# A change to a kernel

A Trainium2 kernel in raw Bass. Each change is traced through the code before it is run; then its result is given, and at the end why.

## The inputs

From the reference program:

~~~python
kernel_name = 'mk_gnn_ffn_d4_gnn_r32_202eb6'
~~~

The reference program's inputs, by name, type and shape:

~~~text
x: float32 [3125, 256]
src: int32 [50000]
dst: int32 [50000]
L0_gnn_W: float32 [256, 256]
L0_gnn_att_src: float32 [4, 64]
L0_gnn_att_dst: float32 [4, 64]
L0_gnn_bias: float32 [256]
L0_ffn_router_w: float32 [8, 256]
L0_ffn_w1: float32 [8, 256, 256]
L0_ffn_b1: float32 [8, 256]
L0_ffn_w2: float32 [8, 256, 256]
L0_ffn_b2: float32 [8, 256]
L1_gnn_W1: float32 [256, 256]
L1_gnn_a1_src: float32 [4, 64]
L1_gnn_a1_dst: float32 [4, 64]
L1_gnn_W2: float32 [256, 256]
L1_gnn_a2_src: float32 [1, 256]
L1_gnn_a2_dst: float32 [1, 256]
L1_ffn_U_i: float32 [256, 256]
L1_ffn_V_i: float32 [256, 256]
L1_ffn_b_i: float32 [256]
L1_ffn_U_f: float32 [256, 256]
L1_ffn_V_f: float32 [256, 256]
L1_ffn_b_f: float32 [256]
L1_ffn_U_c: float32 [256, 256]
L1_ffn_V_c: float32 [256, 256]
L1_ffn_b_c: float32 [256]
L1_ffn_U_o: float32 [256, 256]
L1_ffn_V_o: float32 [256, 256]
L1_ffn_b_o: float32 [256]
L2_gnn_W1: float32 [256, 256]
L2_gnn_b1: float32 [256]
L2_gnn_W2: float32 [256, 256]
L2_gnn_b2: float32 [256]
L2_gnn_W3: float32 [256, 256]
L2_gnn_b3: float32 [256]
L2_ffn_Wr: float32 [256, 8]
L2_ffn_br: float32 [8]
L2_ffn_ln_g: float32 [8, 256]
L2_ffn_ln_b: float32 [8, 256]
L2_ffn_W1: float32 [8, 256, 1024]
L2_ffn_b1: float32 [8, 1024]
L2_ffn_W2: float32 [8, 1024, 256]
L2_ffn_b2: float32 [8, 256]
L3_gnn_W: float32 [256, 256]
L3_ffn_Wg: float32 [256, 8]
L3_ffn_bg: float32 [8]
L3_ffn_W1: float32 [8, 256, 512]
L3_ffn_b1: float32 [8, 512]
L3_ffn_W2: float32 [8, 512, 256]
L3_ffn_b2: float32 [8, 256]
~~~

## The kernel

This version passes the check below. Parts that the changes do not touch are left out, as marked.

~~~python
import concourse.bass as bass
from concourse import mybir
from contextlib import ExitStack, contextmanager
N, E, D = 3125, 50000, 256
P, T = 125, 25
HUGE = 1.0e30
CAP = 3.0e38
TOL = 2.0 ** -18
EPS = 1e-5
W, FOLD, ROWE = 17, 782, 3070
SLOTS = 56
ROWS, LINE, LIST = 4 * W, 32 * 5, 96 * 5
GROUPS = [range(4 * g, min(4 * g + 4, T)) for g in range(7)]
PAIRS = [range(t, min(t + 2, T)) for t in range(0, T, 2)]
# ... lines 15 to 18 left out
class Sig:
    def __init__(self, sem):
        self.sem, self.count, self.base = sem, 0, 0
    def by(self, k=1, times=1):
        self.count += k * times
        return self.sem, k
    def at(self, n):
        return self.sem, self.base + n
    def now(self):
        return self.sem, self.count
class Bodies:
    def __init__(self, block):
        self.block, self.given = block, set()
# ... lines 32 to 42 left out
    def sync(self, fn):
        return self.body("sync", self.block.sync, fn)
# ... lines 45 to 49 left out
class Core:
    def __init__(self, nc, a):
        self.nc, self.a = nc, a
        self.signals, self.spare, self.tensors, self.way = {}, {}, 0, "main"
    def sig(self, name, kind=""):
        key = self.way + kind, name
        if key not in self.signals:
            spare = self.spare.setdefault(self.way + kind, [])
            self.signals[key] = spare.pop() if spare else Sig(self.nc.alloc_semaphore(f"{self.way}{kind}_{name}"))
# ... lines 59 to 67 stand in the diff
    def softs(self, name, n):
        return [self.sig(f"{name}{i}", "_soft") for i in range(n)]
# ... lines 70 to 77 left out
    def sb(self, ctx, shape, dt=f32):
        self.tensors += 1
        return ctx.enter_context(self.nc.sbuf_tensor(f"sb{self.tensors}", shape, dt))
# ... lines 81 to 84 left out
def two_starts(e, out, src, sig):
    for lo, hi in ((0, 112), (112, P)):
        e.dma_start(out[lo:hi], src[lo:hi]).then_inc(*sig.by(16))
# ... lines 88 to 91 left out
class LayerNorm:
    def __init__(self, k, ctx, src, dst, tag="ln", loaded=None):
        self.loaded = loaded
        self.src, self.dst, self.k = src, dst, k
        self.st, self.mv, self.rs = k.sb(ctx, [P, T, 6]), k.sb(ctx, [P, T, 2]), k.sb(ctx, [P, T, 2])
        self.both, self.apart = k.sb(ctx, [P, T, 2]), k.sb(ctx, [P, T])
        self.stats, self.root, self.normed = k.sig(tag + "_stats"), k.sig(tag + "_root"), k.sig(tag + "_normed")
# ... lines 99 to 128 left out
    def scalar(self, e):
        e.wait_ge(*self.stats.at(5))
        e.activation(self.rs[:, :, 0], self.mv[:, :, 1], ACT.Sqrt, scale=1.0 / D,
                     bias=self.k.epsc[0:P, :]).then_inc(*self.root.by())
    def scalar_rows(self, e):
        e.wait_ge(*self.stats.at(8))
        for t in range(T):
            e.activation(self.dst[:, t, :], self.src[:, t, :], ACT.Identity, scale=self.rs[:, t, 1:2],
                         bias=self.rs[:, t, 0:1]).then_inc(*self.normed.by())
# ... lines 138 to 151 left out
    def __init__(self, k, src, XT, normed=None, banks=8):
        self.k, self.src, self.XT, self.normed, self.banks = k, src, XT, normed, banks
        self.full = k.sig("xt_full")
        self.out = [k.sig("xt_low"), k.sig("xt_high")]
# ... lines 156 to 191 left out
    def __init__(self, k, turned, w, loaded):
        self.k, self.turned, self.w, self.loaded = k, turned, w, loaded
        self.full = k.sig("rows_full")
        self.out = [k.sig("rows_even"), k.sig("rows_odd")]
# ... lines 196 to 202 left out
        for i, ts in enumerate(PAIRS):
# ... lines 204 to 234 left out
        self.over = [k.sb(c, [P, 400]) for _ in range(3)]
# ... lines 236 to 242 left out
        self.part, self.flags = k.sb(c, [128, 1]), k.sb(c, [1, 2])
        self.pad, self.bad, self.full = k.sb(c, [8, 1095]), k.sb(c, [P, 2]), k.sb(c, [1, T])
# ... lines 245 to 248 left out
        self.floats, self.lasts, self.rows_set, self.counted, self.tallied, self.summed, self.placed, self.vs = (
            k.sig(s) for s in ("dst_floats", "lasts_spread", "rows_set", "begins_counted", "edges_tallied",
                               "edges_summed", "begins_placed", "vstep"))
        self.found_in = k.softs("found_in", 5)
    def sync(self, e):
        dst = self.k.a["dst"]
        e.dma_start(self.de[:, :], dst.rearrange("(p c) -> p c", p=P)).then_inc(*self.dst_in.by(16))
        e.dma_start(self.se[:, :], self.k.a["src"].rearrange("(p c) -> p c", p=P)).then_inc(*self.src_in.by(16))
# ... lines 257 to 307 left out
        vs, rec, sf, over = self.vs, self.rec, self.sf, self.over
# ... lines 309 to 345 left out
        vs, over = self.vs, self.over
# ... lines 347 to 396 left out
        self.k, self.odd, self.id16, self.last = k, odd, id16, T - 3 + odd
# ... lines 398 to 506 left out
    def sync(self, e, t):
        m = self.order(t)
        e.wait_ge(*self.neg_made.at(m + 1))
        two_starts(e, self.k.NEG[t], self.mask[:, :], self.neg_out)
        e.wait_ge(*self.cols_out.at(7 * (m + 1)))
        two_starts(e, self.k.ADJ16[t], self.cols[:, :, :].rearrange("p t i -> p (t i)"), self.adj_out)
# ... lines 513 to 515 left out
class InverseRoots:
    def __init__(self, k, ctx):
        self.k, self.tmp = k, k.sb(ctx, [P, T, 3])
        self.vs, self.summed, self.rooted = k.sig("root_step"), k.sig("deg_ready"), k.sig("deg_rooted")
# ... lines 520 to 534 left out
class Heads:
    def __init__(self, k, ctx, turned, WT, WN, AB, H, C, HA, SD):
        self.k, self.turned, self.H, self.C, self.HA, self.SD = k, turned, H, C, HA, SD
        self.inputs = (WT, WN, AB)
# ... lines 539 to 544 stand in the diff
    def sync(self, e):
        for t, ap, s in zip((self.wn[:, :, :], self.ab[:, :, :], self.w[:, :, 0:D]),
                            (self.inputs[1], self.inputs[2], self.inputs[0]),
                            (self.wn_in, self.ab_in, self.w_in)):
            e.dma_start(t, ap.rearrange("(k p) n -> p k n", p=128)).then_inc(*s.by(16))
    def ones(self):
        return self.HA[:, :, 0:self.terms].rearrange("p t (h c) -> p t h c", c=self.C + 1)
    def gpsimd(self, e):
        e.memset(self.ones()[:, :, :, self.C:self.C + 1], 1.0).then_inc(*self.ones_set.by())
# ... lines 554 to 562 left out
    def scalar_first(self, e):
        e.wait_ge(*self.wa_full.at(1))
        src = self.k.PS[:, 7, 0:128].rearrange("p (x n) -> p x n", x=2)[:, :, 0:2 * self.H]
        e.activation(self.w[:, :, D:self.n], src, ACT.Copy).then_inc(*self.wa_out.by())
    def banks(self, i):
        return (6 + 2 * i) % 8
    def tensor(self, e, ahead=None):
        k = self.k
        e.wait_ge(*self.w_in.at(16))
        for i, ts in enumerate(PAIRS):
# ... lines 573 to 583 left out
            m.then_inc(*self.full.by())
# ... lines 585 to 587 left out
        for i, ts in enumerate(PAIRS):
# ... lines 589 to 599 left out
class ToTable:
    def __init__(self, k, heads):
        self.k, self.heads, self.out = k, heads, k.sig("table_out")
    def sync(self, e):
        h = self.heads
        rows = self.k.HR.rearrange("(t p) c -> p t c", p=P)
        for i0, i1 in ((0, 4), (4, 7), (7, 10), (10, 12), (12, 13)):
            t0, t1 = 2 * i0, min(2 * i1, T)
            e.wait_ge(*h.out.at(i1))
            two_starts(e, rows[:, t0:t1, :], h.HA[:, t0:t1, 0:h.terms + h.H], self.out)
# ... lines 610 to 614 left out
        ioP, part = k.sb(ctx, [128, P], bf16), k.sb(ctx, [128, T])
# ... lines 616 to 628 left out
        terms, part9 = k.sb(ctx, [128, W, 9]), k.sb(ctx, [P, 9])
# ... lines 630 to 1063 left out
class CloseFirst:
    def __init__(self, k, ctx, bias):
        self.k, self.bias = k, bias
        self.rec, self.o, self.o2 = (k.sb(ctx, [P, 4, n]) for n in (1, 64, 64))
    def signals(self, k):
        self.vs, self.o_made, self.low_made, self.low_exp = (
            k.sig(s) for s in ("vstep", "o_made", "low_made", "low_exp"))
# ... lines 1071 to 1081 left out
    def scalar(self, e, b):
        e.wait_ge(*self.o_made.at(b + 1))
        e.activation(self.o2[:, :, :], self.o[:, :, :], ACT.Relu, scale=-1.0).then_inc(*self.low_made.by())
        e.wait_ge(*self.low_made.now())
        e.activation(self.o2[:, :, :], self.o2[:, :, :], ACT.Exp, scale=-1.0).then_inc(*self.low_exp.by())
# ... lines 1087 to 1093 left out
class CloseSecond:
    def __init__(self, k, ctx, H1):
        self.H1, self.rec = H1, k.sb(ctx, [P, 4, 1])
    def signals(self, k):
        self.vs = k.sig("vstep")
# ... lines 1099 to 1112 left out
SETS = [range(0, 6), range(6, 12), range(12, 18), range(18, 25)]
class Counts:
    SLOTS = [0, 6, 0, 6]
    def __init__(self, k, ctx):
        self.k, self.flat = k, k.sb(ctx, [P, 13 * N + 1], f16)
        self.ADS = self.flat[:, 0:13 * N].rearrange("p (n c) -> p n c", c=N)
# ... lines 1119 to 1131 stand in the diff
        self.k = k
        flat = H1[:, :, :].rearrange("p t d -> p (t d)")
        self.SR, self.R1 = flat[:, 0:N], flat[:, N:2 * N]
        self.M, self.c1, self.c2, self.s2, self.s8 = (k.sb(ctx, [P, T]) for _ in range(5))
        self.negs = [k.sb(ctx, [P, N], bf16) for _ in range(3)]
    def beside(self, heads, turned):
        self.heads, self.turned = heads, turned
        self.signals()
    def signals(self):
        k = self.k
        self.neg_in, self.neg_used = k.sigs("neg_in", 3), k.sig("neg_used")
        self.source_full, self.source_out = k.sig("source_rows_full"), k.sig("source_rows_out")
        self.vs, self.own_set = k.sig("ahead_step"), k.sig("own_terms_set")
        self.own_full, self.own_out = k.sig("own_rows_full"), k.sig("own_rows_out")
    def sync(self, e, bs):
        for b in bs:
            if b >= 3:
                e.wait_ge(*self.neg_used.at(b - 2))
            two_starts(e, self.negs[b % 3][:, :], self.k.NEG[b], self.neg_in[b % 3])
# ... lines 1151 to 1153 left out
        for g, ts in enumerate(GROUPS):
# ... lines 1155 to 1163 left out
        for g, ts in enumerate(GROUPS):
# ... lines 1165 to 1168 left out
    def scalar_own(self, e):
        heads = self.heads
        e.wait_ge(*heads.out.at(13))
# ... lines 1172 to 1175 left out
        for g, ts in enumerate(GROUPS):
# ... lines 1177 to 1181 left out
        for g, ts in enumerate(GROUPS):
# ... lines 1183 to 1192 left out
    def vector_terms(self, e, x, seen, SD, vs, done):
        lo, hi = SETS[x][0], SETS[x][-1] + 1
# ... lines 1195 to 1203 left out
    def vector(self, e, SD):
# ... lines 1205 to 1207 left out
        e.wait_ge(*self.heads.terms_out.at(1))
        self.vector_terms(e, 0, len(self.FIRST), SD, self.vs, None)
def dense_attention(k, counts, ahead, HA, SD, H1):
    nc = k.nc
    with ExitStack() as ctx:
        ahead.signals()
        R1, c2, s2, s8, held = ahead.R1, ahead.c2, ahead.s2, ahead.s8, len(SETS[0])
# ... lines 1215 to 1219 left out
        ads_in, vs, max_set = k.sigs("ads_in", 2), k.sig("vstep"), k.sig("max_set")
# ... lines 1221 to 1225 left out
        with k.block() as block:
            @block.sync
            def _(e):
                def load_masks(bs):
                    for b in bs:
                        if b >= held + 3:
# ... lines 1232 to 1245 stand in the diff
                    x, ts = halves[q]
                    if q % 2 == 0 and x > 0:
# ... lines 1248 to 1269 left out
            def _(e):
                def read_half(q):
                    x, ts = halves[q]
                    lo, n = 4 * P * (q % 2), len(ts) * P
                    e.wait_ge(*half_full.at(q + 1))
                    e.activation(R2[x % 2][:, lo:lo + n], k.bank(7, n, P), ACT.Copy).then_inc(*half_read.by())
                for u in range(len(units) + 3):
                    if u < len(units):
                        x, j = units[u]
                        lo, n = span(x)
# ... lines 1280 to 1288 left out
                        e.activation(work[u % 7][:, 0:n], R1[:, lo:lo + n], ACT.Relu,
                                     bias=s8[:, j:j + 1]).then_inc(*relued.by())
                    if u >= 3:
                        x, j = units[u - 3]
                        lo, n = span(x)
# ... lines 1294 to 1297 left out
            def _(e):
# ... lines 1299 to 1309 left out
                for u in range(len(units) + 3):
                    if u < len(units):
                        x, j = units[u]
                        lo, n = span(x)
# ... lines 1314 to 1530 left out
    for value, way in ((0, "listed"), (1, "unlisted")):
# ... lines 1532 to 1536 left out
    counts = {s: s.count for spare in k.spare.values() for s in spare}
# ... lines 1538 to 1622 left out
def gat_stage(k, bias, src, WT, WN, AB, H, C, HA, SD, counts=None, ahead=None):
    first = bias is not None
    nc, a = k.nc, k.a
    with ExitStack() as c:
        XT = k.sb(c, [128, 2, N])
        norm = None
        if src is None:
            XN = k.sb(c, [P, T, D])
# ... lines 1631 to 1633 left out
        turned = Transposed(k, src, XT, norm.normed if norm else None)
        heads = Heads(k, c, turned, a[WT], a[WN], a[AB], H, C, HA, SD)
# ... lines 1636 to 1639 left out
        with k.block() as block:
            @block.sync
            def _(e):
                if first:
                    edges.sync(e)
                heads.sync(e)
# ... lines 1646 to 1654 stand in the diff
                        two_starts(e, k.X[:, t:t + 5, :], rows[:, t:t + 5, :], x_in[t // 5])
                    edges.sync_next(e)
                    e.dma_start(bias[:, :], broadcast_row(a["L0_gnn_bias"], P)).then_inc(*bias_in.by(16))
# ... lines 1658 to 1666 left out
            def _(e):
                heads.gpsimd(e)
                if first:
                    edges.gpsimd(e)
                    e.wait_ge(*norm.normed.at(T))
                    e.tensor_tensor(k.X[:, :, :], k.X[:, :, :], src[:, :, :], ALU.add)
            @block.tensor
            def _(e):
# ... lines 1675 to 1687 left out
                if first:
                    e.wait_ge(*heads.out.at(13))
# ... lines 1690 to 1720 left out
def recurrence(k, HS, XN):
    nc = k.nc
    with ExitStack() as ctx:
        XG = k.sb(ctx, [128, L, 6, NC])
        V = k.sb(ctx, [128, 2, 6, 128])
# ... lines 1726 to 1743 left out
    def __init__(self, k, ctx, XG, HS, V):
        self.k, self.XG, self.HS, self.V = k, XG, HS, V
        self.H = [k.sb(ctx, [128, 2, NC + 1]) for _ in range(2)]
        self.C = [k.sb(ctx, [128, 2, NC + 1]) for _ in range(2)]
        self.Cs, self.Gt = k.sb(ctx, [128, 2, NC]), k.sb(ctx, [128, 6, NC])
        self.t1, self.t2, self.t3 = (k.sb(ctx, [128, 2, NC]) for _ in range(3))
        self.df, self.ft, self.go_on = k.sb(ctx, [128, 4]), k.sb(ctx, [1, 2]), k.sb(ctx, [1, 1], i32)
# ... lines 1751 to 1888 left out
        XT = k.sb(c, [128, 2, N])
# ... lines 1890 to 1893 left out
        turned = Transposed(k, XN, XT, norm.normed)
        u_in, v_in, b_in = k.sig("u_in"), k.sig("v_in"), k.sig("b_in")
        full, biased = k.sig("gate_full"), [k.sig("gate_biased_even"), k.sig("gate_biased_odd")]
        items = [(g, m6) for g in range(7) for m6 in range(6)]
# ... lines 1898 to 1950 left out
        ordered, full, added = k.sig("ordered"), k.sig("order_full"), k.sig("order_added")
# ... lines 1952 to 1979 left out
class Convolution:
    RING = 9
    GROUPS = [range(t, min(t + 4, T)) for t in range(0, T, 4)]
    JOINT = [range(0, 2), range(2, 6), range(6, 10), range(10, 13)]
    SLOT = [3, 4] + [i + 5 for i in range(2, 13)]
    def __init__(self, k, ctx, XN, weights, biases, dis, loops, HS=None, room=None):
        self.k, self.weights, self.biases, self.dis, self.loops = k, weights, biases, dis, loops
        self.layers = n = len(weights)
        self.XN, self.HS = XN, HS
        self.hi, self.lo = ([k.sb(ctx, [P, T, D], f16)] for _ in range(2))
# ... lines 1990 to 2002 left out
        self.bias = [k.sb(ctx, [128, D]) for _ in biases]
# ... lines 2004 to 2013 left out
        self.st, self.mv, self.rs = k.sb(ctx, [P, T, 6]), k.sb(ctx, [P, T, 2]), k.sb(ctx, [P, T, 2])
# ... lines 2015 to 2138 left out
        ts = self.GROUPS[g]
# ... lines 2140 to 2233 left out
    def scalar_root(self, e, g):
        t0, t1 = self.tiles(g)
        e.wait_ge(*self.joined.at(5 * g + 4))
        e.activation(self.rs[:, t0:t1, 0], self.mv[:, t0:t1, 1], ACT.Sqrt, scale=1.0 / D,
                     bias=self.k.epsc[0:P, :]).then_inc(*self.rooted.by())
# ... lines 2239 to 2259 left out
        e.activation(y, y, ACT.Relu, bias=self.columns[:, n, h:h + 1]).then_inc(*self.yt_out.by())
    def scalar_rows(self, e, u):
        n, t, r = u // T, u % T, u - T
        e.wait_ge(*self.multiplied.at(r + 1))
        if t == 0:
            e.wait_ge(*self.scale_made.at(n))
        e.activation(self.hi[n % 2][:, t, :], self.k.PS[0:P, 4 + u % 2, 0:D], ACT.Copy,
                     scale=self.there[n % 2][:, t:t + 1]).then_inc(*self.hi_out.by())
# ... lines 2268 to 2347 left out
        firsts, ends = [self.SLOT[g[0]] for g in self.JOINT], [g[-1] + 1 for g in self.JOINT]
# ... lines 2349 to 2423 left out
        ts = self.GROUPS[g]
# ... lines 2425 to 2477 left out
    def run(self):
        with self.k.block() as block:
            block.sync(self.sync)
            block.gpsimd(self.gpsimd)
            block.tensor(self.tensor)
            block.scalar(self.scalar)
            block.vector(self.vector)
class UnlistedConvolution:
    def __init__(self, k, ctx, Y):
        self.k, self.Y = k, Y
        self.XT, self.HS = k.sb(ctx, [128, 2, N]), k.sb(ctx, [P, T, D])
# ... lines 2489 to 2538 left out
def recurrence_and_convolutions(k, XN):
    with ExitStack() as c:
        room = k.sb(c, [128, T * D])
        HS = room[:, 0:2 * N].rearrange("p (s x c) -> p s x c", s=L, x=2)
# ... lines 2543 to 2550 left out
def convolutions(k, XN, HS, room):
# ... lines 2552 to 2556 left out
    def any_order():
        with ExitStack() as c:
            Y = k.sb(c, [P, T, D])
# ... lines 2560 to 2581 left out
def last_convolution(k, XN):
# ... lines 2583 to 2586 left out
    def any_order():
        with ExitStack() as c:
            Y = k.sb(c, [P, T, D])
# ... lines 2590 to 2597 left out
            conv.layer(a["L3_gnn_W"], k.dis1, LayerNorm(k, c, k.X, Y), None, finish)
        normalised(k, XN)
# ... lines 2600 to 2620 stand in the diff
        if c == 0:
            e.wait_ge(*self.got_in[p].at(64))
        for t in self.tiles(p):
            if c > 0:
                e.wait_ge(*self.used[0].at(t + 1))
            e.scalar_tensor_tensor(self.k.X[:, t, :], self.got[c][:, t, :], self.weight[c][:, t:t + 1],
                                   self.k.X[:, t, :], ALU.mult, ALU.add).then_inc(*self.used[c].by())
    def vector_stats(self, e, p):
        ts = self.tiles(p)
# ... lines 2630 to 2644 left out
    def scalar_root(self, e, p):
        t0, t1 = self.tiles(p)[0], self.tiles(p)[-1] + 1
        e.wait_ge(*self.spread.at(p + 1))
        e.activation(self.rs[:, t0:t1, 0], self.mv[:, t0:t1, 1], ACT.Sqrt, scale=1.0 / D,
                     bias=self.k.epsc[0:P, :]).then_inc(*self.rooted.by())
    def vector_root(self, e, p):
        t0, t1 = self.tiles(p)[0], self.tiles(p)[-1] + 1
        e.wait_ge(*self.rooted.at(p + 1))
        e.reciprocal(self.rs[:, t0:t1, 1], self.rs[:, t0:t1, 0]).then_inc(*self.inverse.by())
        e.wait_ge(*self.step.at(4 * p + 4))
# ... lines 2655 to 2667 stand in the diff
            for t in PAIRS[i]:
                m = e.tensor_scalar(self.XN[:, t, :], self.k.X[:, t, :], self.rs[:, t, 1:2], self.rs[:, t, 0:1],
                                    ALU.mult, ALU.add)
            m.then_inc(*self.last_normed.by())
    def turned(self, i):
# ... lines 2673 to 2734 stand in the diff
            if p > 0:
                self.vector_root(e, p - 1)
            self.vector_add(e, p, 1)
            self.vector_stats(e, p)
        self.vector_root(e, 4)
# ... lines 2740 to 2752 stand in the diff
             self.xt_full, self.xt_out, self.last_xt_out) = (
                k.sig(x) for x in ("part_stats", "part_step", "part_spread", "part_rooted", "part_inverse",
# ... lines 2755 to 2763 left out
class Keep:
    def __init__(self, k, ctx, hid, W1, W2, CC, scale, weight=None):
        self.k, self.hid, self.W1, self.W2, self.CC = k, hid, W1, W2, CC
        self.nh, self.width = hid // 128, hid // 128 + (4 if scale else 0)
        self.expert = k.sb(ctx, [128, SLOTS], i32)
        self.source, self.target = k.sb(ctx, [128, SLOTS], i32), k.sb(ctx, [128, SLOTS], i32)
        self.weight = weight or [k.sb(ctx, [P, T]) for _ in range(2)]
        self.L, self.O1, self.O2, self.K = (k.sb(ctx, [P, T, 8]) for _ in range(4))
        self.s1, self.b2s = k.sb(ctx, [P, T, 1]), k.sb(ctx, [128, 8, D])
        self.w1, self.w2 = k.sb(ctx, [128, 8, 2, hid]), k.sb(ctx, [128, 8, self.nh, D])
        self.consts = k.sb(ctx, [128, 8, self.width])
        self.w1_in, self.w2_in, self.con_in, self.b2_in = (
            k.sig(x) for x in ("w1_in", "w2_in", "con_in", "b2_in"))
    def sync(self, e, b2):
        e.dma_start(self.consts[:, :, :], self.CC.rearrange("(e p) w -> p e w", p=128)).then_inc(*self.con_in.by(16))
        e.dma_start(self.b2s[:, :, :].rearrange("p e n -> p (e n)"),
                    broadcast_row(b2.rearrange("e n -> (e n)"), 128)).then_inc(*self.b2_in.by(16))
# ... lines 2781 to 2793 stand in the diff
        return self.w2[:, 4:8, :, :].rearrange("p e k n -> p (e k n)")[:, 0:2 * N].rearrange("p (h n) -> p h n", h=2)
    def signals(self):
        self.ws, self.logits_made, self.logits_exp = (
            self.k.sig(x) for x in ("weight_step", "router_logits", "router_exp"))
# ... lines 2798 to 2834 left out
    def loaded(self, e):
        e.wait_ge(*self.w1_in.at(128))
        e.wait_ge(*self.con_in.at(16))
        e.wait_ge(*self.b2_in.at(16))
class Routing:
    def __init__(self, k, ctx, turned, Wr, bias, keep):
        self.k, self.turned, self.Wr, self.bias, self.keep = k, turned, Wr, bias, keep
        self.wr, self.br = k.sb(ctx, [128, 2, 128]), k.sb(ctx, [P, 8])
        self.K, self.R, self.io, self.s1 = keep.K, k.sb(ctx, [P, T, 8]), k.sb(ctx, [P, 8]), keep.s1
        self.wr_in, self.br_in, self.numbered = k.sig("wr_in"), k.sig("br_in"), k.sig("numbered")
        self.vs, self.full = k.sig("vstep"), k.sig("logits_full")
    def sync(self, e):
        e.dma_start(self.wr[:, :, 0:8], self.Wr.rearrange("(k p) n -> p k n", p=128)).then_inc(*self.wr_in.by(16))
        if self.bias is not None:
            e.dma_start(self.br[:, :], broadcast_row(self.bias, P)).then_inc(*self.br_in.by(16))
# ... lines 2850 to 2852 left out
    def tensor(self, e, g):
# ... lines 2854 to 2861 left out
        m.then_inc(*self.full.by())
# ... lines 2863 to 2875 left out
    def vector(self, e):
# ... lines 2877 to 2879 left out
        e.wait_ge(*self.full.at(7))
# ... lines 2881 to 2886 left out
        self.best(e, L, O1)
        e.wait_ge(*vs.now())
# ... lines 2889 to 2896 stand in the diff
        self.ones = k.sb(ctx, [P, 128], bf16)
        self.run = [k.sb(ctx, [128, T, 8]) for _ in range(2)]
        self.tot = k.sb(ctx, [128, T, 8])
        self.steps, self.order, self.part = k.sb(ctx, [128, T]), k.sb(ctx, [128, SLOTS]), k.sb(ctx, [128, 1])
        self.number, self.spot, self.rest = k.sb(ctx, [P, 2 * T]), k.sb(ctx, [128, 128]), k.sb(ctx, [128, SLOTS])
        self.over, self.nt = k.sb(ctx, [128, 8, T]), k.sb(ctx, [128, 8])
# ... lines 2903 to 2910 left out
        self.hot_set, self.inverted = k.sig("hot_set"), k.sig("inverted")
        self.number_set, self.part_set = k.sig("number_set"), k.sig("part_set")
    def gpsimd(self, e):
# ... lines 2914 to 2923 left out
        iota(e, self.part[:, :], [[0, 1]], up=1).then_inc(*self.tri_set.by())
    def tensor(self, e):
# ... lines 2926 to 2937 left out
        m.then_inc(*self.inverted.by())
    def scalar(self, e):
        e.wait_ge(*self.number_set.at(1))
        e.activation(self.hot_q[:, 0, :, :], self.hot_q[:, 0, :, :], ACT.Copy,
                     scale=self.part[0:P, 0:1]).then_inc(*self.part_set.by())
    def vector(self, e):
        k, vs, keep, te, place, tmp, sf = (self.k, self.vs, self.keep, self.te, self.place, self.tmp, self.sf)
# ... lines 2945 to 2956 left out
        run = self.run[1]
# ... lines 2958 to 2960 left out
        e.tensor_tensor(self.tot[:, :, :], run[:, :, :], all8, ALU.subtract).then_inc(*vs.by())
# ... lines 2962 to 2991 left out
                        ALU.bitwise_and).then_inc(*vs.by())
        e.wait_ge(*vs.now())
# ... lines 2994 to 3009 stand in the diff
                            ALU.is_equal).then_inc(*self.hot_set.by())
        u, second, none = self.u, self.second, self.none
        e.wait_ge(*self.inverted.at(1))
        e.tensor_copy(u[:, :], k.PS[:, 7, SLOTS:2 * SLOTS]).then_inc(*vs.by())
# ... lines 3014 to 3016 left out
        e.scalar_tensor_tensor(u[:, :], k.PS[:, 7, 0:SLOTS], float(T), u[:, :], ALU.mult, ALU.add).then_inc(*vs.by())
# ... lines 3018 to 3025 left out
        e.tensor_tensor(keep.target[:, :], none[:, :], u[:, :], ALU.add).then_inc(*vs.by())
        e.wait_ge(*vs.now())
        e.tensor_scalar(keep.source[:, :], second[:, :], 0.0, None, ALU.max).then_inc(*vs.by())
def experts(k, keep, room, hid, scale, norm, out, joined):
    nc = k.nc
    nh, nb, width = keep.nh, (hid + 511) // 512, keep.width
    with ExitStack() as ctx:
# ... lines 3033 to 3048 left out
        if joined:
            got = None
        elif hid < 1024:
            got = k.sb(ctx, [P, 5, 2, 5, D])
        else:
# ... lines 3054 to 3060 stand in the diff
        stored = k.sig("stored")
        keep.signals()
        best = k.YT[0:2 * N, :].rearrange("(c p t) d -> p c t d", p=P, c=2)
        def hidden(n, c):
            return k.PS[:, 1 + nb * (n % 2) + c // 4, (c % 4) * 128:(c % 4) * 128 + 128]
        with k.block() as block:
# ... lines 3067 to 3076 stand in the diff
                if out is not None:
                    rows = out.rearrange("(t p) d -> p t d", p=P)
                    for n, ts in enumerate(parts):
                        e.wait_ge(*used.at(10 * (n + 1)))
                        two_starts(e, rows[:, ts[0]:ts[-1] + 1, :], k.X[:, ts[0]:ts[-1] + 1, :], stored)
                    e.wait_ge(*stored.now())
            @block.gpsimd
            def _(e):
                for i in range(-3, SLOTS + 2):
                    n = i + 3
                    if n < SLOTS:
                        if n >= 4:
                            e.wait_ge(*row_turned.at(n - 3))
                        e.indirect_dma_start(rows[n % 4][:, :], None, k.XR,
                                             indirect(keep.source[:, n:n + 1])).then_inc(*row_in[n % 4].by(16))
                    n = i - 2
                    if 0 <= n < SLOTS:
                        e.wait_ge(*y_out.at(n + 1))
                        e.indirect_dma_start(k.YT, indirect(keep.target[:, n:n + 1]), ys[n % 4][:, :],
                                             None).then_inc(*y_stored[n % 4].by(16))
# ... lines 3097 to 3134 left out
            def _(e):
                keep.loaded(e)
                value = {}
                for i in range(SLOTS + 2):
# ... lines 3139 to 3165 left out
                    if 0 <= n < SLOTS:
                        v = value.pop(n)
                        e.wait_ge(*down_full.at(n + 1))
                        if n >= 4:
                            e.wait_ge(*y_stored[n % 4].at(16 * (n // 4)))
# ... lines 3171 to 3175 left out
                e.wait_ge(*keep.ws.now())
                for n, ts in enumerate(parts):
                    e.wait_ge(*got_in[n].at(64))
# ... lines 3179 to 3198 left out
def mixture(k, XW, made, hid, W1, Wr, bias, norm, b2, CC, W2, residual, twice,
            out=None, joined=None):
    nc, a = k.nc, k.a
    with ExitStack() as ctx:
        keep = Keep(k, ctx, hid, a[W1], a[W2], a[CC], twice, joined.weight if joined else None)
        with ExitStack() as c:
            XN, XT = XW[0:P, :, :], keep.turned_rows(c)
            first = None if made else LayerNorm(k, c, k.X, XN)
            turned = Transposed(k, XN, XT, first.normed if first else None, banks=6)
            second = LayerNorm(k, c, XN, XN, "ln2") if twice else None
            last = second if second else first
# ... lines 3210 to 3218 stand in the diff
                    routing.sync(e)
                    keep.sync(e, a[b2])
                    if k.listed and hid == 256:
# ... lines 3222 to 3224 left out
                    for t0 in range(0, T, 5):
                        if last:
                            e.wait_ge(*last.normed.at(t0 + 5))
# ... lines 3228 to 3234 stand in the diff
                def _(e):
                    routing.gpsimd(e)
                    placed.gpsimd(e)
                    if residual:
                        e.wait_ge(*first.normed.at(T))
# ... lines 3240 to 3254 left out
                def _(e):
# ... lines 3256 to 3258 left out
                        turned.vector(e, second.vector_stats if second else None)
                    if second:
                        second.vector(e, rows=False, counted=first is None)
# ... lines 3262 to 3268 stand in the diff
def program(nc, a):
    k = Core(nc, a)
    with ExitStack() as top:
        k.ADJ16 = nc.dram_tensor("adj16", (T, P, N), f16).ap()
        k.NEG = nc.dram_tensor("neg", (T, P, N), bf16).ap()
# ... lines 3274 to 3283 left out
        k.early = [Sig(nc.alloc_semaphore(s)) for s in ("counts_early", "later_counts_early")]
        k.first_out = [Sig(nc.alloc_semaphore(s)) for s in ("first_neg_out", "first_adj_out")]
        k.unlisted = 0
        k.PS = top.enter_context(nc.psum_tensor("ps", [128, 8, 512], f32))
        k.X = k.sb(top, [P, T, D])
        k.ident, k.ones, k.epsc = k.sb(top, [128, 128]), k.sb(top, [128, 128]), k.sb(top, [128, 1])
        k.deg, k.dis0, k.dis1 = (k.sb(top, [P, T]) for _ in range(3))
        k.redo = k.sb(top, [1, 1], i32)
        k.at = k.sb(top, [128, T], i32)
# ... lines 3293 to 3300 left out
        def rest():
# ... lines 3302 to 3305 left out
            with ExitStack() as c0:
                H1 = k.sb(c0, [P, T, D])
                with ExitStack() as c:
# ... lines 3309 to 3318 stand in the diff
                    counts = Counts(k, c)
                    ahead = Ahead(k, c, H1) if k.listed else None
                    gat_stage(k, None, H1, "L1_gnn_W2T", "L1_gnn_W2", "L1_gnn_AB2", 1, 256, HB, SD, counts, ahead)
                    attention_layer_three(k, counts, ahead, HB, SD, H1)
            with ExitStack() as c:
                XN = k.sb(c, [128, T, D])
# ... lines 3325 to 3327 left out
            with ExitStack() as c:
                XN = k.sb(c, [128, T, D])
# ... lines 3330 to 3345 left out
    for name, key in (("L0_gnn_WT", "L0_gnn_W"), ("L1_gnn_W1T", "L1_gnn_W1"), ("L1_gnn_W2T", "L1_gnn_W2"),
                      ("L0_ffn_router_wT", "L0_ffn_router_w")):
# ... lines 3348 to 3376 left out
~~~

## The check

Each version is built for the chip and then run in the instruction-level simulator with its race detector on. The run must end, and the outputs must be finite and agree with the reference within bounds. A version can fail by a data race, a semaphore race, a deadlock, NaN or inf, wrong values, a read of memory that it has not written, or a refusal by the build. The simulator fills memory that was never written with NaN and refuses most reads of bytes that still belong to an earlier tile.

## Change 1, to the kernel above

~~~diff
--- before.py
+++ after.py
@@ -59,9 +59,9 @@
         s = self.signals[key]
         s.base = s.count
         return s
-    def over(self):
+    def over(self, kept=()):
         for kind in ("", "_soft", "_token"):
-            for key in [x for x in self.signals if x[0] == self.way + kind]:
+            for key in [x for x, s in self.signals.items() if x[0] == self.way + kind and s not in kept]:
                 self.spare.setdefault(self.way + kind, []).append(self.signals.pop(key))
     def token(self, name):
         return self.sig(name, "_token")
@@ -539,6 +539,9 @@
         self.n, self.terms = D + 2 * H, H * (C + 1)
         self.w, self.wn = k.sb(ctx, [128, 2, self.n]), k.sb(ctx, [128, 2, D])
         self.ab = k.sb(ctx, [128, 2, 2 * H])
+        self.signals()
+    def signals(self):
+        k = self.k
         self.w_in, self.wn_in, self.ab_in = k.sig("w_in"), k.sig("wn_in"), k.sig("ab_in")
         self.wa_full, self.wa_out, self.ones_set = k.sig("wa_full"), k.sig("wa_out"), k.sig("ones_set")
         self.full, self.out, self.terms_out = k.sig("rows_full"), k.sig("rows_out"), k.sig("terms_out")
@@ -1119,13 +1122,14 @@
         self.early = k.early
         for s in k.early:
             s.count = 0
-    def load(self, e, x, sig):
+    def load(self, e, x, sig, lo=0, hi=7):
         for n, t in enumerate(SETS[x]):
-            two_starts(e, self.ADS[:, self.SLOTS[x] + n, :], self.k.ADJ16[t], sig)
+            if lo <= n < hi:
+                two_starts(e, self.ADS[:, self.SLOTS[x] + n, :], self.k.ADJ16[t], sig)
     def of(self, x, j):
         return self.ADS[:, self.SLOTS[x]:self.SLOTS[x] + len(SETS[x]), j * P:j * P + P]
-    def sync(self, e, x):
-        self.load(e, x, self.early[x])
+    def sync(self, e, x, lo=0, hi=7):
+        self.load(e, x, self.early[x], lo, hi)
 class Ahead:
     FIRST = SETS[0]
     def __init__(self, k, ctx, H1):
@@ -1232,14 +1236,19 @@
                             e.wait_ge(*ahead.neg_used.at(b - held - 2))
                         two_starts(e, ahead.negs[b % 3][:, :], k.NEG[b], ahead.neg_in[b % 3])
                 load_masks(range(held, held + 3))
-                counts.sync(e, 1)
-                load_masks(range(held + 3, 15))
+                for n in range(3):
+                    counts.sync(e, 1, 2 * n, 2 * n + 2)
+                    load_masks([held + 3 + n])
+                load_masks(range(12, 15))
                 e.wait_ge(*masked.at(T))
-                counts.load(e, 2, ads_in[0])
-                load_masks(range(15, 21))
+                for n in range(3):
+                    counts.load(e, 2, ads_in[0], 2 * n, 2 * n + 2)
+                    load_masks([15 + n])
+                load_masks(range(18, 21))
                 e.wait_ge(*masked.at(2 * T))
-                counts.load(e, 3, ads_in[1])
-                load_masks(range(21, T))
+                for n in range(4):
+                    counts.load(e, 3, ads_in[1], 2 * n, 2 * n + 2)
+                    load_masks([21 + n])
             @block.tensor
             def _(e):
                 def spread_half(q):
@@ -1646,9 +1655,11 @@
                 if ahead:
                     ahead.sync(e, range(0, 3))
                 if counts:
-                    counts.sync(e, 0)
+                    counts.sync(e, 0, 0, 3)
                 if ahead:
                     ahead.sync(e, range(3, len(SETS[0])))
+                if counts:
+                    counts.sync(e, 0, 3)
                 if first:
                     rows = a["x"].rearrange("(t p) d -> p t d", p=P)
                     for t in range(0, T, 5):
@@ -2600,21 +2611,25 @@
     either(k, listed, any_order)
 class JoinedFront:
     PARTS = [range(0, 2), range(2, 5), range(5, 8), range(8, 11), range(11, 13)]
-    def __init__(self, k, ctx, got):
-        self.k, self.ctx, self.got = k, ctx, got
+    def __init__(self, k, ctx, got, WT, WN, AB, SD):
+        self.k, self.got = k, got
         self.weight = [k.sb(ctx, [P, T]) for _ in range(2)]
         self.ys = [k.sb(ctx, [128, D]) for _ in range(4)]
+        self.heads = Heads(k, ctx, None, k.a[WT], k.a[WN], k.a[AB], 4, 64, None, SD)
+    def begin(self, got_in):
+        self.got_in = got_in
+        self.heads.signals()
     def tiles(self, p):
         return range(PAIRS[self.PARTS[p][0]][0], PAIRS[self.PARTS[p][-1]][-1] + 1)
-    def sync(self, e):
+    def sync_ahead(self, e):
         self.heads.sync(e)
-        for s in self.y_stored:
-            e.wait_ge(*s.at(16 * (SLOTS // 4)))
+    def sync_rows(self, e):
         best = self.k.YT[0:2 * N, :].rearrange("(c p t) d -> p c t d", p=P, c=2)
         for p in range(5):
             t0, t1 = self.tiles(p)[0], self.tiles(p)[-1] + 1
             for c in range(2):
                 two_starts(e, self.got[c][:, t0:t1, :], best[:, c, t0:t1, :], self.got_in[p])
+    def sync(self, e):
         self.table.sync(e)
         self.table.sync_end(e)
     def vector_add(self, e, p, c):
@@ -2655,13 +2670,13 @@
         e.wait_ge(*self.inverse.at(2 * p + 1))
         e.scalar_tensor_tensor(self.rs[:, t0:t1, 0], self.mv[:, t0:t1, 0], -1.0, self.rs[:, t0:t1, 1], ALU.mult,
                                ALU.mult).then_inc(*self.inverse.by())
-    def scalar_rows(self, e, p):
+    def scalar_rows(self, e, i):
+        p = [n for n, part in enumerate(self.PARTS) if i in part][0]
         e.wait_ge(*self.inverse.at(2 * p + 2))
-        for i in self.PARTS[p]:
-            for t in PAIRS[i]:
-                m = e.activation(self.XN[:, t, :], self.k.X[:, t, :], ACT.Identity, scale=self.rs[:, t, 1:2],
-                                 bias=self.rs[:, t, 0:1])
-            m.then_inc(*self.normed.by())
+        for t in PAIRS[i]:
+            m = e.activation(self.XN[:, t, :], self.k.X[:, t, :], ACT.Identity, scale=self.rs[:, t, 1:2],
+                             bias=self.rs[:, t, 0:1])
+        m.then_inc(*self.normed.by())
     def vector_rows(self, e, p):
         e.wait_ge(*self.inverse.at(2 * p + 2))
         for i in self.PARTS[p]:
@@ -2673,62 +2688,71 @@
         t0, n = PAIRS[i][0], len(PAIRS[i])
         return (self.XT[:, :, t0 * P:(t0 + n) * P].rearrange("p h (t i) -> p t h i", i=P),
                 self.k.PS[:, i % 2, 0:2 * n * P].rearrange("p (t h i) -> p t h i", h=2, i=P))
+    def tensor_turn(self, e, i):
+        last = self.PARTS[4][0]
+        e.wait_ge(*(self.normed.at(i + 1) if i < last else self.last_normed.at(i - last + 1)))
+        if i >= 2:
+            e.wait_ge(*self.turned_out(i - 2))
+        for n, t in enumerate(PAIRS[i]):
+            for h in range(2):
+                at = (2 * n + h) * P
+                m = e.transpose(self.k.PS[:, i % 2, at:at + P], self.XN[:, t, h * 128:h * 128 + 128],
+                                self.k.ident[0:P, 0:P])
+        m.then_inc(*self.xt_full.by())
+    def turned_out(self, i):
+        last = self.PARTS[4][0]
+        return self.xt_out.at(i + 1) if i < last else self.last_xt_out.at(i - last + 1)
+    def tensor_features(self, e, i):
+        e.wait_ge(*self.turned_out(i))
+        if i >= 3:
+            e.wait_ge(*self.heads.out.at(i - 2))
+        for n, t in enumerate(PAIRS[i]):
+            for h in range(2):
+                m = e.matmul(self.k.PS[0:P, 2 + 2 * (i % 3) + n, 0:self.heads.n], self.XT[:, h, t * P:t * P + P],
+                             self.heads.w[:, h, :], start=h == 0, stop=h == 1)
+        m.then_inc(*self.heads.full.by())
     def tensor(self, e):
-        k, last = self.k, self.PARTS[4][0]
         self.heads.tensor_first(e)
         e.wait_ge(*self.heads.w_in.at(16))
-        for part in self.PARTS:
-            for i in part:
-                e.wait_ge(*(self.normed.at(i + 1) if i < last else self.last_normed.at(i - last + 1)))
-                if i >= 2:
-                    e.wait_ge(*(self.xt_out.at(i - 1) if i - 2 < last else self.last_xt_out.at(i - 1 - last)))
-                for n, t in enumerate(PAIRS[i]):
-                    for h in range(2):
-                        at = (2 * n + h) * P
-                        m = e.transpose(k.PS[:, i % 2, at:at + P], self.XN[:, t, h * 128:h * 128 + 128],
-                                        k.ident[0:P, 0:P])
-                m.then_inc(*self.xt_full.by())
-            for i in part:
-                e.wait_ge(*(self.xt_out.at(i + 1) if i < last else self.last_xt_out.at(i - last + 1)))
-                if i >= 3:
-                    e.wait_ge(*self.heads.out.at(i - 2))
-                for n, t in enumerate(PAIRS[i]):
-                    for h in range(2):
-                        m = e.matmul(k.PS[0:P, 2 + 2 * (i % 3) + n, 0:self.heads.n], self.XT[:, h, t * P:t * P + P],
-                                     self.heads.w[:, h, :], start=h == 0, stop=h == 1)
-                m.then_inc(*self.heads.full.by())
-    def scalar_turned(self, e, p):
-        for i in self.PARTS[p]:
-            e.wait_ge(*self.xt_full.at(i + 1))
-            out, src = self.turned(i)
-            e.activation(out, src, ACT.Copy).then_inc(*self.xt_out.by())
+        self.tensor_turn(e, 0)
+        self.tensor_turn(e, 1)
+        for i in range(13):
+            self.tensor_features(e, i)
+            if i + 2 < 13:
+                self.tensor_turn(e, i + 2)
+    def scalar_turned(self, e, i):
+        e.wait_ge(*self.xt_full.at(i + 1))
+        out, src = self.turned(i)
+        e.activation(out, src, ACT.Copy).then_inc(*self.xt_out.by())
     def vector_turned(self, e, p):
         for i in self.PARTS[p]:
             e.wait_ge(*self.xt_full.at(i + 1))
             out, src = self.turned(i)
             e.tensor_copy(out, src).then_inc(*self.last_xt_out.by())
-    def scalar_features(self, e, p):
-        h = self.heads
-        for i in self.PARTS[p]:
-            ts, b = PAIRS[i], 2 + 2 * (i % 3)
-            e.wait_ge(*h.full.at(i + 1))
-            for x, t in enumerate(ts):
-                e.activation(h.ones()[:, t, :, 0:h.C],
-                             self.k.PS[0:P, b + x, 0:D].rearrange("p (h c) -> p h c", c=h.C), ACT.Copy)
-            e.activation(h.HA[:, ts[0]:ts[-1] + 1, h.terms:h.terms + 2 * h.H],
-                         self.k.PS[0:P, b:b + len(ts), D:h.n], ACT.Copy).then_inc(*h.out.by())
+    def scalar_features(self, e, i):
+        h, ts, b = self.heads, PAIRS[i], 2 + 2 * (i % 3)
+        e.wait_ge(*h.full.at(i + 1))
+        for x, t in enumerate(ts):
+            e.activation(h.ones()[:, t, :, 0:h.C],
+                         self.k.PS[0:P, b + x, 0:D].rearrange("p (h c) -> p h c", c=h.C), ACT.Copy)
+        e.activation(h.HA[:, ts[0]:ts[-1] + 1, h.terms:h.terms + 2 * h.H],
+                     self.k.PS[0:P, b:b + len(ts), D:h.n], ACT.Copy).then_inc(*h.out.by())
     def scalar(self, e):
+        last, firsts = self.PARTS[4][0], [part[0] for part in self.PARTS]
         self.heads.scalar_first(e)
         e.wait_ge(*self.heads.ones_set.at(1))
-        for p in range(4):
-            self.scalar_root(e, p)
-            if p > 0:
-                self.scalar_features(e, p - 1)
-            self.scalar_rows(e, p)
-            self.scalar_turned(e, p)
-        self.scalar_root(e, 4)
-        self.scalar_features(e, 3)
-        self.scalar_features(e, 4)
+        self.scalar_root(e, 0)
+        self.scalar_rows(e, 0)
+        self.scalar_rows(e, 1)
+        for i in range(14):
+            if i + 2 in firsts:
+                self.scalar_root(e, firsts.index(i + 2))
+            if i < last:
+                self.scalar_turned(e, i)
+            if i > 0:
+                self.scalar_features(e, i - 1)
+            if i + 2 < last:
+                self.scalar_rows(e, i + 2)
     def vector(self, e):
         for p in range(5):
             self.vector_add(e, p, 0)
@@ -2740,13 +2764,12 @@
         self.vector_rows(e, 4)
         self.vector_turned(e, 4)
         self.heads.vector(e)
-    def run(self, WT, WN, AB, SD):
-        k, a = self.k, self.k.a
+    def run(self):
+        k = self.k
         with ExitStack() as c:
-            HA, self.XT, self.XN = k.sb(c, [P, T, 268]), k.sb(c, [128, 2, N]), k.sb(c, [P, T, D])
+            self.heads.HA, self.XT, self.XN = k.sb(c, [P, T, 268]), k.sb(c, [128, 2, N]), k.sb(c, [P, T, D])
             self.st, self.mv, self.rs = k.sb(c, [P, T, 6]), k.sb(c, [P, T, 2]), k.sb(c, [P, T, 2])
             self.both, self.apart = k.sb(c, [P, T, 2]), k.sb(c, [P, T])
-            self.heads = Heads(k, c, None, a[WT], a[WN], a[AB], 4, 64, HA, SD)
             self.table = ToTable(k, self.heads)
             self.used = k.sigs("rows_added", 2)
             (self.stats, self.step, self.spread, self.rooted, self.inverse, self.normed, self.last_normed,
@@ -2781,13 +2804,12 @@
         for x in range(8):
             e.dma_start(self.w1[:, x, :, :],
                         self.W1[x].rearrange("(k p) n -> p k n", p=128)).then_inc(*self.w1_in.by(16))
-        self.sync_w2(e, range(4 if self.hid == 1024 else 8))
+        if self.hid < 1024:
+            self.sync_w2(e, range(8))
     def sync_w2(self, e, some):
         for x in some:
             e.dma_start(self.w2[:, x, :, :],
                         self.W2[x].rearrange("(k p) n -> p k n", p=128)).then_inc(*self.w2_in.by(16))
-    def sync_late(self, e):
-        self.sync_w2(e, range(4 if self.hid == 1024 else 8, 8))
     def turned_rows(self, ctx):
         if self.hid < 1024:
             return self.k.sb(ctx, [128, 2, N])
@@ -2889,8 +2911,8 @@
         e.scalar_tensor_tensor(R[:, :, :], O1[:, :, :], -HUGE, L[:, :, :], ALU.mult, ALU.add).then_inc(*vs.by())
         self.best(e, R, O2)
 class Placed:
-    def __init__(self, k, ctx, keep, room, free):
-        self.k, self.keep, self.free = k, keep, free
+    def __init__(self, k, ctx, keep, room):
+        self.k, self.keep = k, keep
         self.hot_r = room[0:P, 2816:6016].bitcast(bf16).rearrange("p (j r) -> p j r", r=128)
         self.hot_q = room[0:P, 0:2800].bitcast(bf16).rearrange("p (f j q) -> p f j q", f=2, q=SLOTS)
         self.sel, self.tri = k.sb(ctx, [P, T, 8], bf16), k.sb(ctx, [P, P], bf16)
@@ -2994,16 +3016,12 @@
         e.tensor_copy(self.qf[:, :], self.qi[:, :])
         e.tensor_copy(self.rf[:, :], self.ri[:, :]).then_inc(*vs.by())
         e.wait_ge(*vs.now())
-        if self.free:
-            e.wait_ge(*self.free[0].at(96))
         e.tensor_tensor(self.hot_q[:, 0, :, :], self.order[0:P, :].unsqueeze(1).broadcast_to([P, 2 * T, SLOTS]),
                         self.qf[:, :].unsqueeze(2).broadcast_to([P, 2 * T, SLOTS]), ALU.is_equal).then_inc(*vs.by())
         e.wait_ge(*vs.now())
         e.tensor_tensor(self.hot_q[:, 1, :, :], self.hot_q[:, 0, :, :],
                         self.number[:, :].unsqueeze(2).broadcast_to([P, 2 * T, SLOTS]),
                         ALU.mult).then_inc(*self.number_set.by())
-        if self.free:
-            e.wait_ge(*self.free[1].at(64))
         for j in range(0, 2 * T, 10):
             e.tensor_tensor(self.hot_r[:, j:j + 10, :], self.spot[0:P, :].unsqueeze(1).broadcast_to([P, 10, 128]),
                             self.rf[:, j:j + 10].unsqueeze(2).broadcast_to([P, 10, 128]),
@@ -3054,7 +3072,7 @@
             got = w1f[0:P, 0:5 * 10 * D].rearrange("p (g c t d) -> p g c t d", g=5, c=2, t=5)
         row_in, y_stored, got_in = k.softs("row_in", 4), k.softs("y_stored", 4), k.sigs("got_in", 5)
         if joined:
-            joined.y_stored, joined.got_in = y_stored, got_in
+            joined.begin(got_in)
         con_set, row_turned, row_out, up_full, h_out, down_full, y_out, used = (
             k.sig(s) for s in ("con_set", "slot_turned", "slot_out", "up_full", "h_out", "down_full", "y_out",
                                "got_used"))
@@ -3067,10 +3085,12 @@
             @block.sync
             def _(e):
                 if joined:
-                    e.nop()
-                    return
+                    joined.sync_ahead(e)
                 for s in y_stored:
                     e.wait_ge(*s.at(16 * (SLOTS // 4)))
+                if joined:
+                    joined.sync_rows(e)
+                    return
                 for n, ts in enumerate(parts):
                     for c in range(2):
                         two_starts(e, got[:, n, c, :, :], best[:, c, ts[0]:ts[-1] + 1, :], got_in[n])
@@ -3210,9 +3230,9 @@
             routing = Routing(k, c, turned, a[Wr], a[bias] if bias else None, keep)
             rows_out = [k.sig("rows_out"), k.sig("late_rows_out")]
             if hid < 1024:
-                placed = Placed(k, c, keep, XT[:, :, :].rearrange("p h n -> p (h n)"), [])
+                placed = Placed(k, c, keep, XT[:, :, :].rearrange("p h n -> p (h n)"))
             else:
-                placed = Placed(k, c, keep, XW[:, :, :].rearrange("p t d -> p (t d)"), rows_out)
+                placed = Placed(k, c, keep, keep.w2[:, 0:4, :, :].rearrange("p e k n -> p (e k n)"))
             with k.block() as block:
                 @block.sync
                 def _(e):
@@ -3228,7 +3248,9 @@
                         two_starts(e, rows[:, t0:t0 + 5, :], XN[:, t0:t0 + 5, :], rows_out[t0 // 15])
                     if hid == 1024:
                         e.wait_ge(*routing.full.at(7))
-                        keep.sync_late(e)
+                        keep.sync_w2(e, range(4, 8))
+                        e.wait_ge(*placed.inverted.at(1))
+                        keep.sync_w2(e, range(0, 4))
                     for s in rows_out:
                         e.wait_ge(*s.now())
                 @block.gpsimd
@@ -3262,7 +3284,7 @@
                     routing.vector(e)
                     e.wait_ge(*routing.vs.now())
                     placed.vector(e)
-        k.over()
+        k.over((keep.w1_in, keep.w2_in, keep.con_in, keep.b2_in))
         experts(k, keep, XW, hid, twice, norm, out, joined)
         if not joined:
             k.over()
@@ -3309,10 +3331,10 @@
                     SD = k.sb(c, [P, T, 8])
                     with ExitStack() as c1:
                         XW = k.sb(c1, [128, T, D])
-                        joined = JoinedFront(k, c1, (H1, XW[0:P, :, :]))
+                        joined = JoinedFront(k, c1, (H1, XW[0:P, :, :]), "L1_gnn_W1T", "L1_gnn_W1", "L1_gnn_AB1", SD)
                         mixture(k, XW, False, 256, "L0_ffn_w1", "L0_ffn_router_wT", None, "probs",
                                 "L0_ffn_b2", "L0_ffn_C", "L0_ffn_w2", True, False, None, joined)
-                        joined.run("L1_gnn_W1T", "L1_gnn_W1", "L1_gnn_AB1", SD)
+                        joined.run()
                     attention_layer_two(k, SD, H1)
                 with ExitStack() as c:
                     HB, SD = k.sb(c, [P, T, 259]), k.sb(c, [P, T, 2])
~~~

### Trace

1. Hunks, in order.
- `over(kept=())`: keeps some Sigs out of the spare list.
- `Heads`: its semaphores move to `signals()`, still called by `__init__`.
- `Counts.load/sync`: `lo`, `hi` sub-ranges of `ADS` slots.
- `dense_attention` sync: adjacency loads interleaved with mask loads.
- `gat_stage` sync: set 0 is loaded as tiles 0-2, masks 3-5, tiles 3-5.
- `JoinedFront`: owns `Heads` earlier; `sync` is split; the tensor and scalar loops are re-pipelined over pairs (PSUM banks 0-1 and 2-7).
- `Keep.sync`: for hid 1024 no early `w2`; `sync_late` is gone.
- `Placed`: `free` waits removed; for 1024 its room moves from `XW` to `w2[:,0:4]`.
- `experts`: sync queue runs `sync_ahead`, `y_stored` waits, `sync_rows`.
- `mixture`: `w2` 4-7 after `routing.full`, 0-3 after `placed.inverted`; `k.over((...))` keeps four Sigs.

2. `over`. `s not in kept` compares by identity, since the printed part of `Sig` has no equality method. Kept names are `w1_in`, `w2_in`, `con_in`, `b2_in`. Does a later `k.sig` rebase one? The names requested in the printed part of `experts` are others (`con_set`, `got_in`, `up_full`...). They remain keyed until the next plain `over()`: `if not joined: k.over()` for the other mixtures. For the joined one the release would lie in `run`, whose end is left out.

3. `Heads.signals` runs twice for the joined front. At construction it makes `rows_out`, and `mixture` later asks `k.sig("rows_out")`: the same Sig, hence a collision? Heads issues nothing in that block. `k.over(...)` then releases it, and `joined.begin(got_in)` calls `self.heads.signals()` for nine Sigs. Experts use `row_out`, not `rows_out`, and `con_in`/`w1_in`, not `w_in`. The increments in `sync_ahead` and the wait `self.heads.w_in.at(16)` in `run` therefore refer to one base. Names in the omitted lines of `experts` cannot be tested.

4. `HA` is `None` at construction. `self.terms = H * (C + 1)` needs only numbers; `ones()` reads `HA` in `run`, after `self.heads.HA = k.sb(...)`. `SD` is allocated on the line before the constructor. `w`, `wn`, `ab` live in `c1`, which outlives `mixture`; their growth is 2112+2048+64 bytes, and other terms of that phase (X, H1, XW at 25600 each, XT 25000, w1 and w2 at 16384 each, b2s 8192) leave ample room.

5. `sync_rows` now writes `H1` and `XW` while `experts` still runs, and `XW` is its `room`. Could an expert still read `room`? The queue first waits each `y_stored[s].at(16 * (SLOTS // 4))`, that is 224 on four semaphores, all 56 slots. A stored slot follows `y_out`, which follows `down_full`; the earlier gather, transpose, up-projection and `h_out` feed that. Work on slots in `room` is therefore behind the wait. What exactly lies in `room` is left out; router weights use `keep` tiles. `ys` belongs to `joined`.

6. Is YT complete when it is read? The same full-count waits settle it; the Trainium skill's DMA page says only the full 16 means landed. `got_in[p]` gets 2 copies × 2 starts × 16 = 64 and `vector_add` waits 64. The old code incremented it only in `run`, so the vector body cannot have waited for it in `experts` when joined. No `k.sig("got_in")` stands between.

7. Tensor order: turn 0, turn 1, features 0, turn 2, features 1, turn 3, ..., features 10, turn 12, features 11, features 12. Scalar order: root 0, rows 0, rows 1; i=0: root 1, turned 0, rows 2; i=1: turned 1, features 0, rows 3; i=3: root 2, turned 3, features 2, rows 5; i=6 has root 3; i=9: root 4, turned 9, features 8; i=10: turned 10, features 9; i=11..13: features 10, 11, 12.

8. Is there a cycle? At scalar i=6, `turned(6)` needs turn 6, which needs `normed.at(7)` (rows 6, issued at i=4), `turned_out(4)` and tensor's preceding features 4. Features 4 needs `heads.out.at(2)`, scalar features 1 at i=2. All are earlier. Features(5) on scalar needs tensor features 5, which follows turn 6 and needs `turned_out(5)` and `heads.out.at(3)`: also earlier.

9. Vector coupling: root 1 at i=0 waits `spread.at(2)`; vector reaches stats 1 after `vector_root(0)`, whose `rooted.at(1)` came first on scalar. Rows 2 wait `inverse.at(4)`, from `vector_root(1)` in trip p=2, whose `rooted.at(2)` has been issued. Root 3 at i=6 precedes rows 8 likewise. Root 4 at i=9 needs stats 4, in vector trip p=4 after `vector_root(3)`. Tail: vector root 4, rows 11 and 12, then turned 11 and 12. Turn 11 waits `last_normed.at(1)`, turn 12 `last_normed.at(2)`, both made before vector waits `xt_full.at(12)`. No cycle.

10. PSUM: turn i overwrites bank i%2 after `turned_out(i-2)`; turn 12 reuses bank 0 after scalar's pair 10, while vector reads bank 1. Features i uses banks 2+2*(i%3) and the next, freed by `heads.out.at(i-2)`, pair i-3 finished. Features 2 takes banks 6 and 7, and bank 7 held the small product read by `scalar_first`. `xt_out.at(3)` is incremented by a later activation than `wa_out`; the skill's PSUM page gives ScalarE a strict FIFO, though FIFO alone is an issue claim. An explicit `wa_out` wait would be in the omitted `tensor_first`. Between that copy and `xt_out.at(1)`, scalar's rows also feed tensor through `normed`, so pair 0's chain is at least as long as before this change.

11. Set loads: `held`=6. Set 1 goes as tiles 0-1, mask 9, tiles 2-3, mask 10, tiles 4-5, mask 11. Mask 9 waits `neg_used.at(1)`, mask 10 `at(2)`. Could vector need the third piece before using masks 6 and 7? Those masks produce set 1's terms, which precede set 1's units. Set 2: masks 15 and 16 wait at 7 and 8, meaning masks 12 and 13 used; both were loaded before. Set 3: pieces 0-1, 2-3, 4-5, 6; masks 21-23 wait 13-15, using masks 18-20, already requested. Totals stay 192, 192 and 224. The mask loop itself is left out, but terms precede weights by data flow.

12. `gat_stage`: `ahead.sync(range(3,6))` waits `neg_used.at(1..3)` before set 0's last half. `Ahead.vector` ends with `vector_terms(...)`, none of whose printed arguments is `ADS`; a dependence on the counts is not visible. Without `ahead`, the two `counts.sync` calls simply cover 0-2 and 3-5.

13. Placement at 1024: `w2[:,0:4]` flattens to 4·8·256 = 8192 words; `hot_r` ends at 6016. `turned_rows` uses `w2[:,4:8]`, disjoint. Thus the removed `free` waits, which protected `XW` rows being stored, have no target. Sync waits `placed.inverted.at(1)` before overwriting 0-3. The last matmul gives that count; tensor's reads complete in program order, and vector afterwards reads only PSUM bank 7.

14. Does `inverted` depend on sync's remaining work? Routing and constants are requested earlier, and no `w2` byte is needed by routing. Order 4-7 then 0-3 still gives 8×16 = 128. The consumer's wait is left out; expert numbers are run-time values, so only the full count would make sense. `w2_in` is kept, so its base survives.

15. No certain failure was found. The riskiest access is `sync_rows` into `XW` inside `experts`; the four `y_stored` waits close it as far as printed. The next is `w2` 0-3 over the hot matrices, closed by `placed.inverted.at(1)`. Remaining doubt lies in omitted names and room layout. The forecast is a pass.

Verdict before the run: it passes the check (chance of passing: 84 in 100).

### Result

The version passed the check. It also gave the right result on a Trainium2 chip.

## Why change 1 passed

A near version deadlocked:

~~~text
DeadlockException: Deadlock detected!
simulate(): machine quiescent with 5 timeline(s) still parked — deadlock:
  Core 0: PL waits for SP, SP waits for PL.
  The program has branches, so an instruction said to be still to come may never run.
  Core 0: PL is stuck at I-7930 (RegisterMove, just before kernel.py:3110): main_wa_full (Sem126) is 120 and must be >= 121. SP I-13896 (DMACopy, kernel.py:698) would add 16, but comes 65 instructions after I-7892, where SP is stuck; 284 more instructions would add to it.
[cut]
~~~

From that version to this one:

~~~diff
--- before.py
+++ after.py
@@ -60,7 +60,7 @@
         s.base = s.count
         return s
-    def over(self):
+    def over(self, kept=()):
         for kind in ("", "_soft", "_token"):
-            for key in [x for x in self.signals if x[0] == self.way + kind]:
+            for key in [x for x, s in self.signals.items() if x[0] == self.way + kind and s not in kept]:
                 self.spare.setdefault(self.way + kind, []).append(self.signals.pop(key))
     def token(self, name):
@@ -3285,5 +3285,5 @@
                     e.wait_ge(*routing.vs.now())
                     placed.vector(e)
-        k.over()
+        k.over((keep.w1_in, keep.w2_in, keep.con_in, keep.b2_in))
         experts(k, keep, XW, hid, twice, norm, out, joined)
         if not joined:
~~~

The near version's `over` hands every Sig of its way to `spare`, and `k.sig` may give any spare Sig to a new name and run `s.base = s.count`. `Keep` still holds `w1_in`, `w2_in`, `con_in`, `b2_in` when `mixture` calls `k.over`; `experts` then waits on them, as in `keep.loaded`: `self.w1_in.at(128)`. If a new name took that Sig, its 128 would already be in `count`, so the wait would ask for 128 beyond what was issued. This change makes that easier: `joined.begin(got_in)` draws the nine printed `Heads` names while `experts` is set up. `k.over((keep.w1_in, ...))` with `s not in kept` leaves the four out of `spare`. This rule comes from the code.

The near version lacks only those lines. Its Pool stuck before line 3110 is, by counting the printed lines, before the `indirect_dma_start` gather behind `row_turned.at(n - 3)`: 120 held, 121 needed, so one more count of `row_turned` never came, likely the first transposed slot's; the base is not printed. Tensor was likely waiting on a rebased Keep signal; SP likely sat on `y_stored`. The line-698 DMA that would add 16 is likely a later owner of the recycled semaphore. The message is cut and does not name the rebased signal.

The trace in hindsight. The forecast was right, but the deciding reason was only half reached. Step 14's "`w2_in` is kept, so its base survives" is the true ground; step 2's comparison of names is the right test for the four kept Sigs, which stay keyed, but it did not say that without `kept` a Sig popped from `spare` is rebased under any name, and step 15 ranked `sync_rows` first. Step 4 is false: "`SD` is allocated on the line before the constructor"; two lines, the `with` and `XW`, stand between. Step 13 is false: vector "reads only PSUM bank 7"; it also reads `u`, `none` and `second` in SBUF. Steps 3, 5, 10, 11, 12 and 14 leaned in part on left-out lines. The pass settles, for the simulated run, the doubts on `room`, on bank 7 after `wa_out` and on the order of set loads.

To carry over. When a change draws more names from a recycled semaphore pool after a release, check every signal still held by a longer-lived object: the pool can rebase it under a different name, so comparing names alone does not close the risk.
